# A change to a kernel

A Trainium2 kernel in Tile for eight cores. Each change is traced through the code before it is run; then its result is given, and at the end why.

## The inputs

From the reference program:

~~~python
kernel_name = 'mk_macaron_d2_jaxref_r8_5182d2'
~~~

The reference program's inputs, by name, type and shape, before any split over the cores:

~~~text
L0_attn_hidden_states: bfloat16 [2, 1024, 256]
L0_attn_Wq: bfloat16 [256, 256]
L0_attn_Wk: bfloat16 [256, 256]
L0_attn_Wv: bfloat16 [256, 256]
L0_attn_Wo: bfloat16 [256, 256]
L0_ffn_proj1: bfloat16 [1024, 256]
L0_ffn_proj1_bias: bfloat16 [1024]
L0_ffn_proj2: bfloat16 [256, 1024]
L0_ffn_proj2_bias: bfloat16 [256]
L0_ffn_gate_w: bfloat16 [256, 8]
L1_attn_Wq: bfloat16 [2048, 256]
L1_attn_Wk: bfloat16 [512, 256]
L1_attn_Wv: bfloat16 [512, 256]
L1_attn_Wo: bfloat16 [256, 2048]
L1_attn_bo: bfloat16 [256]
L1_ffn_W1: bfloat16 [6, 1024, 256]
L1_ffn_B1: bfloat16 [6, 1024]
L1_ffn_W2: bfloat16 [6, 256, 1024]
L1_ffn_B2: bfloat16 [6, 256]
L1_ffn_LN_G: bfloat16 [5, 256]
L1_ffn_LN_B: bfloat16 [5, 256]
~~~

## The kernel

This version passes the check below. Parts that the changes do not touch are left out, as marked.

~~~python
import numpy as np
import ml_dtypes
from contextlib import ExitStack
from concourse import mybir, bass
from concourse.masks import make_identity
dt = mybir.dt
AF = mybir.ActivationFunctionType
ALU = mybir.AluOpType
AX = mybir.AxisListType
BF = dt.bfloat16
F32 = dt.float32
EPS = 1e-5
BETA = 0.5
LO, HI = 1e-20, 1e20
def input_shard_spec():
    return {}
def _tables():
    t = np.arange(8)[:, None] + 8 * np.arange(128)[None, :]
    p = np.arange(128)
# ... lines 20 to 52 stand in the diff
            return pp.tile(shape, dtype, name="T", tag="T", bufs=2)
        def W(shape, dtype, tag, bufs=2):
            return wp.tile(shape, dtype, name=tag, tag=tag, bufs=bufs)
# ... lines 56 to 64 stand in the diff
        nc.scalar.dma_start(out=xb[:], in_=Xv[bass.ds(pida, 1)].rearrange("j p b d -> (j p) b d"))
        p1r = ap0.tile([1, 1024], BF, name="p1r")
# ... lines 67 to 93 stand in the diff
        G.memset(nhalf[:], -0.5)
        ones = cp.tile([128, 1], F32, name="ones")
        G.memset(ones[:], 1.0)
        stl = [cp.tile([128, 9], F32, name=f"st{k}") for k in range(4)]
        for k in range(4):
            V.memset(stl[k][:, 6:8], 0.0)
            V.memset(stl[k][:, 8:9], 256.0 * EPS)
        wz = ap0.tile([128, 512], BF, name="wz")
# ... lines 102 to 115 stand in the diff
        nb1 = [cp.tile([128, 256], BF, name=f"nb1_{b}") for b in range(2)]
        def ln_hat(src, nh=None):
            st = stl[cnt[0] % 4]
            cnt[0] += 1
            mv = W([128, 2], F32, "mv", 4)
            rs = W([128, 1], F32, "rs", 4)
            V.bn_stats(out=st[:, 0:6], in_=src)
            V.bn_aggr(out=mv[:], in_=st[:])
            G.tensor_tensor(out=rs[:], in0=mv[:, 1:2], in1=nhalf[:], op=ALU.pow)
            if nh is None:
                nh = W([128, 256], BF, "nh", 4)
            V.tensor_scalar(out=nh[:], in0=src, scalar1=mv[:, 0:1], scalar2=rs[:],
                            op0=ALU.subtract, op1=ALU.mult)
            return nh
        def to_T(nh, dst):
            evac(trans(nh), dst, None)
        def evac(tp, dst=None, off=BETA):
            if dst is None:
                dst = W([128, 2, 128], BF, "nT")[:]
            if off is None:
                V.tensor_copy(out=dst, in_=tp[:])
            else:
                V.tensor_scalar(out=dst, in0=tp[:], scalar1=off, scalar2=None, op0=ALU.add)
            return dst
        def trans(nh):
            tp = TP([128, 2, 128])
# ... lines 142 to 158 stand in the diff
            T.matmul(out=y[:], lhsT=idn[:], rhs=nb, start=True, stop=False)
            for hc in range(6):
                T.matmul(out=y[:], lhsT=hT[:, hc, :], rhs=w2[:, hc, :], start=False, stop=False)
            return y
        def mm2b(y, hT, w2):
            for hc in range(6, 8):
                T.matmul(out=y[:], lhsT=hT[:, hc, :], rhs=w2[:, hc, :], start=False, stop=hc == 7)
# ... lines 166 to 177 stand in the diff
            mm2b(y, hT, w2)
            post(t, y)
        def post_mid(i, nh_out=None, nb_out=None):
            def f(t, y):
                d = st_[t]
# ... lines 183 to 189 stand in the diff
                else:
                    add()
            return f
        def start1(t, src, nh_out=None, nb_out=None):
            d = st_[t]
# ... lines 195 to 201 stand in the diff
            return f
        def then(f, g):
            def h(t, y):
                f(t, y)
                g(t)
# ... lines 207 to 217 stand in the diff
            V.tensor_scalar(out=ok[:], in0=sums, scalar1=LO, scalar2=None, op0=ALU.is_gt)
            V.scalar_tensor_tensor(out=ok[:], in0=sums, scalar=HI, in1=ok[:], op0=ALU.is_lt, op1=ALU.mult)
            okr = W([128, 1], F32, "okr", 1)
            V.tensor_reduce(out=okr[:], in_=ok[:], axis=AX.X, op=ALU.add)
            f = TP([1, 1], F32)
            T.matmul(out=f[:], lhsT=okr[:], rhs=ones[:], start=True, stop=True)
            fi = W([1, 1], dt.int32, "fi", 1)
            V.tensor_copy(out=fi[:], in_=f[:])
            return fi
        def load_flag(fi, n):
            _, (v,) = nc.values_load_multi_w_load_instructions(
                fi[:], min_val=0, max_val=n * 128, skip_runtime_bounds_check_because="a count of n*128 flags")
# ... lines 230 to 240 stand in the diff
            V.tensor_scalar(out=sm, in0=sm, scalar1=mx[:], scalar2=None, op0=ALU.subtract)
            S.activation(out=p, in_=sm, func=AF.Exp, scale=scale)
            for half in range(2):
                tp = TP([128, 4, 128])
                for j in range(4):
                    T.transpose(out=tp[:, j, :], in_=p[:, (half * 4 + j) * 128:(half * 4 + j + 1) * 128],
                                identity=idn[:])
                V.tensor_copy(out=pt[:, half * 4:half * 4 + 4, :], in_=tp[:])
            c = Y([128, nd + 1])
            for kb in range(8):
                T.matmul(out=c[:], lhsT=pt[:, kb, :], rhs=vf[:, kb, :], start=kb == 0, stop=kb == 7)
            rc = W([128, 1], F32, "rcf", 1)
            V.reciprocal(out=rc[:], in_=c[:, nd:nd + 1])
            return c, rc
        def scratch(t0, t1, t2, t3, nd):
            fp = {"sm": t0.bitcast(F32), "kf": t1[:, 0:1024], "mneg": t1[:, 1024:2048],
                  "p": t2[:, 0:1024], "pt": t2[:, 1024:2048].rearrange("p (k f) -> p k f", f=128),
                  "qf": t3[:, 0:128], "cf": t3[:, 128:256],
                  "vf": t3[:, 256:256 + 8 * (nd + 1)].rearrange("p (k f) -> p k f", k=8)}
            V.tensor_scalar(out=fp["mneg"], in0=m01[:], scalar1=1.0, scalar2=3e38,
                            op0=ALU.subtract, op1=ALU.mult)
            return fp
        ap = ap0
        KG = ap.tile([128, 2, 8, 2, 128], BF, name="KG")
        VG = ap.tile([128, 2, 8, 272], BF, name="VG")
        P0 = [ap.tile([128, 16, 128], BF, name=f"P0_{k}") for k in range(8)]
# ... lines 267 to 273 stand in the diff
        wkR = ap.tile([128, 2, 256], BF, name="wkR")
        wqR = ap.tile([128, 2, 256], BF, name="wqR")
        for b in range(2):
            G.memset(va[b][:, :, 16:17], 1.0)
# ... lines 278 to 301 stand in the diff
        sel = ap0.tile([6, 6, 128], BF, name="sel")
        def prep_vec():
            gps = TP([128, 20])
            T.transpose(out=gps[:], in_=vecg[:], identity=idn[:20, :20])
            V.memset(gT[:, :, 0:1], 1.0)
            V.memset(lT[:, :, 0:1], -1.0 / 256.0)
            for k in range(2):
                V.tensor_copy(out=gT[:, k, 1:6], in_=gps[:, k:10:2])
                V.scalar_tensor_tensor(out=lT[:, k, 1:6], in0=gps[:, 10 + k:20:2], scalar=1.0 / BETA,
                                       in1=gT[:, k, 1:6], op0=ALU.mult, op1=ALU.subtract)
            V.tensor_scalar(out=lT[:, :, 1:6], in0=lT[:, :, 1:6], scalar1=1.0 / 256.0, scalar2=None, op0=ALU.mult)
            V.tensor_copy(out=Lm[:], in_=lT[:].rearrange("p k n -> p (k n)").unsqueeze(2).to_broadcast([128, 12, 128]))
            V.tensor_scalar(out=sel[:], in0=idn[0:6, 0:6].unsqueeze(2).to_broadcast([6, 6, 128]),
                            scalar1=1.0 / (256.0 * BETA), scalar2=None, op0=ALU.mult)
        def prep_blk(i):
            for half in range(2):
                sl = slice(half * 512, half * 512 + 512)
                aps = TP([128, 512], F32)
                for k in range(2):
                    T.matmul(out=aps[:], lhsT=Lm[:, 6 * k + i, :], rhs=W1T[i][:, k, sl], start=k == 0, stop=False)
                T.matmul(out=aps[:], lhsT=sel[:, i, :], rhs=b1r[:, sl], start=False, stop=True)
                for k in range(2):
                    V.scalar_tensor_tensor(out=W1T[i][:, k, sl], in0=W1T[i][:, k, sl], scalar=gT[:, k, i:i + 1],
# ... lines 325 to 337 stand in the diff
            V.tensor_tensor(out=t2[:], in0=ps[:, 2:4, :], in1=sinb, op=ALU.mult)
# ... lines 339 to 353 stand in the diff
                for a in range(8):
                    n += cc.remote_dma_broadcast_einops(
# ... lines 356 to 373 stand in the diff
                cc.wait_inc(cc.sems[2 * b + 1], incs[2 * b + 1], acquire=[VG[:, b]])
        table(AF.Exp)
# ... lines 376 to 383 stand in the diff
        nc.sync.dma_start(out=G_b[:], in_=ins["L1_ffn_LN_G"][:, :].partition_broadcast(128))
        LB1 = cp.tile([128, 5, 256], BF, name="LB1")
        nc.sync.dma_start(out=LB1[:], in_=ins["L1_ffn_LN_B"][:, :].partition_broadcast(128))
        for i in range(6):
            W2T.append(wT(ins["L1_ffn_W2"][i], 8, 256, f"W2T{i}"))
        wk1 = wT(ins["L1_attn_Wk"], 2, 512, "wk1")
        wv1 = wT(ins["L1_attn_Wv"], 2, 512, "wv1")
        wq1 = wT(ins["L1_attn_Wq"], 2, 2048, "wq1")
        wo1 = wT(ins["L1_attn_Wo"], 16, 256, "wo1")
        nc.sync.dma_start(out=m01[:], in_=full_d[bass.ds(pids, 1)].rearrange("j p f -> (j p) f"))
        bo_b = cp.tile([128, 256], BF, name="bo_b")
        nc.sync.dma_start(out=bo_b[:], in_=ins["L1_attn_bo"][:].partition_broadcast(128))
        B2_0 = cp.tile([128, 256], BF, name="B2_0")
        xc, xd = xt[1], xt[2]
        def wo0(b):
            cT = W([128, 2, 128], BF, "nT")
            to_T(ctx0[:, b], cT[:])
            y = Y([128, 256])
# ... lines 402 to 431 stand in the diff
            V.reciprocal(out=rc[:], in_=sums0[:, b, :])
            V.tensor_tensor(out=ctx0[:, b].rearrange("p (h e) -> p h e", e=16), in0=Cv[:, :, 0:16],
                            in1=rc[:].unsqueeze(2).to_broadcast([128, 16, 16]), op=ALU.mult)
            if b == 0:
                G.tensor_copy(out=B2_0[:], in_=B2_b[:, 0, :])
                G.tensor_tensor(out=LB1[:], in0=LB1[:], in1=B2_b[:, 1:6, :], op=ALU.add)
            wo0(b)
            start0(b, xc[b])
            if b == 0:
                ready(0)
        fi = flag_branch(sums0[:].rearrange("p b h -> p (b h)"), 32)
        table(AF.Gelu)
        def ffn0_pair(other):
            fin = then(resid(xd, xc), lambda t: start1(t, xd[t], nh1, nb1))
            half_step(0, p1T, p2T, fin, other)
            half_step(1, p1T, p2T, fin)
        ffn0_pair(lambda: ready(1))
        v = load_flag(fi, 32)
        with tc.If(v != 32 * 128, preferred_fallthrough_block=False):
            fp = scratch(*[P0[k][:].rearrange("p h q -> p (h q)") for k in range(4)], 16)
            with tc.For_i(0, 2) as lb:
                with tc.For_i(0, 2) as ld:
# ... lines 454 to 461 stand in the diff
                        V.tensor_scalar(out=ctx0[:, bass.ds(lb, 1), bass.ds((ld * 8 + lh) * 16, 16)]
                                        .rearrange("p b e -> p (b e)"), in0=c[:, 0:16],
                                        scalar1=rcf[:], scalar2=None, op0=ALU.mult)
            for b in range(2):
                wo0(b)
            for b in range(2):
                start0(b, xc[b])
                ready(b)
            ffn0_pair(None)
        es0.close()
        xe, xf = xt[0], xt[1]
        ap = cp
        es1 = ExitStack()
        ap = es1.enter_context(tc.sbuf_pool(name="a1", bufs=1))
        KG = ap.tile([128, 2, 8, 4, 128], BF, name="K1G")
        VG = ap.tile([128, 2, 8, 516], BF, name="V1G")
        RO, RS = [], []
        o = 0
        for kb in range(8):
            RO.append(o)
            RS.append(4 * (128 - 32 * (kb // 2)))
            o += RS[-1]
        NP = 3
        P1 = [ap.tile([128, o], BF, name=f"P1_{k}") for k in range(NP)]
        va = [ap.tile([128, 4, 129], BF, name=f"va1_{b}") for b in range(2)]
        nT2 = ap.tile([128, 2, 2, 128], BF, name="nT2")
        kT = [ap.tile([128, 4, 128], BF, name=f"k1T{b}") for b in range(2)]
        Q1 = ap.tile([128, 4, 2, 128, 4], BF, name="Q1")
        KB = ap.tile([128, 2, 4, 8, 8, 16], BF, name="KB1")
# ... lines 491 to 519 stand in the diff
                incs.append(cc.remote_dma_broadcast_einops(
                    KG[:, b], kT[b][:], remote_sem=cc.sems[2 * b], repeat="R p b f -> S p R b f"))
                n = 0
                for a in range(8):
                    n += cc.remote_dma_broadcast_einops(
                        VG[:, b, a, :], va[b][16 * a:16 * a + 16].rearrange("p h e -> p (h e)"),
                        remote_sem=cc.sems[2 * b + 1], repeat="R r f -> S (R r) f")
                incs.append(n)
            for b in range(2):
                G.memset(va[b][:, :, 128:129], 1.0)
            with tc.manual_schedule(engines=ALL):
                restore()
                ready(0)
                fin = then(resid(xe, xd), lambda t: st_[t].update(nh=ln_hat(xe[t])))
                for i in range(6):
                    pf = post_mid(i) if i < 5 else fin
                    half_step(0, W1T[i], W2T[i], pf, lambda: ready(1))
                    half_step(1, W1T[i], W2T[i], pf,
                              (lambda: ready(0)) if i < 5 else (lambda: to_T(st_[0]["nh"], nT2[:, :, 0, :])))
            kv1(0)
            send1(0)
            to_T(st_[1]["nh"], nT2[:, :, 1, :])
# ... lines 542 to 545 left out
            for k in range(NP):
                for kb in range(1, 8, 2):
                    G.memset(P1[k][:, RO[kb]:RO[kb] + 64], 0.0)
            for b in range(2):
                cc.wait_inc(cc.sems[2 * b], incs[2 * b], acquire=[KG[:, b]])
                cc.wait_inc(cc.sems[2 * b + 1], incs[2 * b + 1], acquire=[VG[:, b]])
        table(AF.Exp)
        def wo1f(b):
            xp = W([128, 256], F32, "xp")
            V.tensor_tensor(out=xp[:], in0=xe[b], in1=bo_b[:], op=ALU.add)
            y = Y([128, 256])
            for h in range(16):
                T.matmul(out=y[:], lhsT=cT1[:, h // 4, b, :, h % 4], rhs=wo1[:, h, :],
                         start=h == 0, stop=h == 15)
            V.tensor_tensor(out=xf[b], in0=y[:], in1=xp[:], op=ALU.add)
        for b in range(2):
            for kv in range(4):
                V.tensor_copy(out=KB[:, b, kv].rearrange("p k R r -> p R k r"),
                              in_=KG[:, b, :, kv, :].rearrange("p R (k r) -> p R k r", r=16))
            for kv in range(4):
                u = b * 4 + kv
# ... lines 567 to 579 stand in the diff
                for mm in range(2):
                    C = Y([128, 2, 129])
                    for mi in range(2):
                        m = mm * 2 + mi
                        for kb in range(2 * m + 2):
                            o = RO[kb] + (m - kb // 2) * 128
                            T.matmul(out=C[:, mi, :], lhsT=P[:, o:o + 128],
                                     rhs=VG[:, b, kb, 129 * kv:129 * kv + 129],
                                     start=kb == 0, stop=kb == 2 * m + 1)
                    V.tensor_copy(out=sums1[:, u, 2 * mm:2 * mm + 2], in_=C[:, :, 128])
                    V.reciprocal(out=rc[:, 2 * mm:2 * mm + 2], in_=sums1[:, u, 2 * mm:2 * mm + 2])
                    V.tensor_tensor(out=ctx[:, 2 * mm:2 * mm + 2, :], in0=C[:, :, 0:128],
                                    in1=rc[:, 2 * mm:2 * mm + 2].unsqueeze(2).to_broadcast([128, 2, 128]),
                                    op=ALU.mult)
                tp = TP([128, 4, 128])
                for m in range(4):
                    T.transpose(out=tp[:, m, :], in_=ctx[:, m, :], identity=idn[:])
                V.tensor_copy(out=cT1[:, kv, b].rearrange("p q g -> p (q g)"),
# ... lines 598 to 600 left out
            if b == 0:
                ready(0)
        fi = flag_branch(sums1[:].rearrange("p b h -> p (b h)"), 32)
        table(AF.Gelu)
        def blk0_pair(other):
            half_step(0, W1T[0], W2T[0], post_mid(0, nh1, nb1), other)
            half_step(1, W1T[0], W2T[0], post_mid(0, nh1, nb1))
        blk0_pair(lambda: ready(1))
        v = load_flag(fi, 32)
        with tc.If(v != 32 * 128, preferred_fallthrough_block=False):
            fp = scratch(*[P1[k][:, 0:2048] for k in range(3)], KG[:, 0].rearrange("p a b c -> p (a b c)"), 128)
            with tc.For_i(0, 2) as lb:
                with tc.For_i(0, 4) as lk:
                    V.tensor_copy(out=fp["kf"], in_=KB[:, bass.ds(lb, 1), bass.ds(lk, 1)]
                                  .rearrange("p b d k R r -> p (b d k R r)"))
                    V.tensor_copy(out=fp["vf"], in_=VG[:, bass.ds(lb, 1), :, bass.ds(lk * 129, 129)]
                                  .rearrange("p b k e -> p (b k) e"))
                    with tc.For_i(0, 4) as lg:
                        V.tensor_copy(out=fp["qf"], in_=Q1[:, bass.ds(lk, 1), bass.ds(lb, 1), :, bass.ds(lg, 1)]
                                      .rearrange("p k b q g -> p (k b q g)"))
                        c, rcf = safe_head(fp, 1.0, 128)
                        V.tensor_scalar(out=fp["cf"], in0=c[:, 0:128], scalar1=rcf[:], scalar2=None, op0=ALU.mult)
                        tp = TP([128, 128])
                        T.transpose(out=tp[:], in_=fp["cf"], identity=idn[:])
                        V.tensor_copy(out=cT1[:, bass.ds(lk, 1), bass.ds(lb, 1), :, bass.ds(lg, 1)]
# ... lines 626 to 628 left out
            for b in range(2):
                start1(b, xf[b])
                ready(b)
# ... lines 632 to 634 left out
        fpool = esf.enter_context(tc.sbuf_pool(name="fin", bufs=1))
# ... lines 636 to 638 left out
        with tc.collective(replica_groups=GRP, shared_outs=[OG[0][:], OG[1][:]], sems=2) as cc:
            with tc.manual_schedule(engines=ALL):
                restore()
                ready(0)
                for i in range(1, 6):
                    pf = post_mid(i) if i < 5 else resid([o_[:] for o_ in ob], xf)
                    half_step(0, W1T[i], W2T[i], pf, lambda: ready(1))
                    half_step(1, W1T[i], W2T[i], pf, (lambda: ready(0)) if i < 5 else None)
            for b in range(2):
                inc = cc.remote_dma_broadcast_einops(OG[b][:], ob[b][:], remote_sem=cc.sems[b],
                                                     repeat="R p f -> S p R f")
# ... lines 650 to 653 left out
~~~

## The check

Each version is built for the chip and then run in the instruction-level simulator with its race detector on. The run must end, and the outputs must be finite and agree with the reference within bounds. A version can fail by a data race, a semaphore race, a deadlock, NaN or inf, wrong values, a read of memory that it has not written, or a refusal by the build. The simulator fills memory that was never written with NaN and refuses most reads of bytes that still belong to an earlier tile. Tile gives a tile its slot at its first write; tiles of one tag take their slots in the order in which the code first writes them, while other ready work may be reordered; a deadlock over slots is found when the kernel is built.

## Change 1, to the kernel above

~~~diff
--- before.py
+++ after.py
@@ -20,33 +20,40 @@
     inv = 1.0 / (10000.0 ** (np.arange(0, 16, 2, dtype=np.float64) / 16.0))
     ang = t[:, None, :] * inv[p % 8][None, :, None]
     sgn = np.where(p % 16 < 8, -1.0, 1.0)[None, :, None]
-    cs = np.stack([np.cos(ang), np.sin(ang) * sgn], axis=2).astype(np.float32)
+    cs = np.concatenate([np.cos(ang), np.sin(ang) * sgn], axis=2).astype(np.float32)
     R, r = p // 16, p % 16
     q = np.arange(16)
     c = np.arange(8)
     m = (8 * r + R)[None, :, None] <= (8 * q[None, None, :] + c[:, None, None])
-    mk = m.astype(ml_dtypes.bfloat16)
+    neg = np.zeros((8, 128, 128), np.float32)
+    for g in range(4):
+        neg[:, 32 * g:32 * g + 16, :] = np.where(m, 0.0, -1e30).transpose(0, 2, 1)
+    eye = np.tile((p[:, None] % 32 == q[None, :]).astype(np.float32), (8, 1, 4))
+    hm = np.concatenate([p[:, None] // 16 == c[None, :], (p[:, None] // 16) % 2 == np.arange(2)[None, :]],
+                        axis=1).astype(np.float32)
     key = (128 * np.arange(8)[:, None, None] + 8 * np.arange(16)[None, None, :]
            + np.arange(8)[None, :, None]).reshape(-1)
     full = (key[None, None, :] <= t[:, :, None]).astype(ml_dtypes.bfloat16)
-    hm = (p[:, None] // 16 == np.arange(8)[None, :]).astype(np.float32)
-    return cs, mk, full, hm
+    f32 = np.concatenate([cs, np.tile(hm, (8, 1, 1))], axis=2)
+    b16 = np.concatenate([m, neg, eye], axis=2).astype(ml_dtypes.bfloat16)
+    tab = np.concatenate([f32, np.ascontiguousarray(b16).view(np.float32)], axis=2)
+    return np.ascontiguousarray(tab), full
 def kernel(tc, ins, outs):
     nc = tc.nc
     out = outs[0]
     V, S, G, T = nc.vector, nc.scalar, nc.gpsimd, nc.tensor
-    cs_np, mk_np, full_np, hm_np = _tables()
-    cs_d = nc.inline_tensor(cs_np, name="rope_cs")
-    mk_d = nc.inline_tensor(mk_np, name="diag_mask")
+    tab_np, full_np = _tables()
+    tab_d = nc.inline_tensor(tab_np, name="tables")
     full_d = nc.inline_tensor(full_np, name="full_mask")
-    hm_d = nc.inline_tensor(hm_np, name="head_mask")
     GRP = [list(range(8))]
     with tc.sbuf_pool(name="const", bufs=1) as cp, \
             tc.sbuf_pool(name="work", bufs=2) as wp, \
             tc.psum_pool(name="psum", bufs=1) as pp, \
             tc.manual_schedule(engines={mybir.EngineType.Pool}):
-        def A(shape, dtype=F32):
-            return pp.tile(shape, dtype, name="A", tag="A", bufs=4)
+        def A2():
+            return pp.tile([128, 2, 512], F32, name="A", tag="A", bufs=2)
+        def A2v():
+            return A2()[:].rearrange("p a (c f) -> p (a c) f", f=128)
         def Y(shape, dtype=F32):
             return pp.tile(shape, dtype, name="Y", tag="Y", bufs=2)
         def TP(shape, dtype=BF):
@@ -56,9 +63,9 @@
         es0 = ExitStack()
         ap0 = es0.enter_context(tc.sbuf_pool(name="a0", bufs=1))
         pida = nc.scalar.partition_id()
-        def wT(src, kt, cols, nm, pool=cp):
+        def wT(src, kt, cols, nm, pool=cp, eng=None):
             t_ = pool.tile([128, kt, cols], BF, name=nm)
-            nc.sync.dma_start_transpose(out=t_[:], in_=src[:, :])
+            (eng or nc.sync).dma_start_transpose(out=t_[:], in_=src[:, :])
             return t_
         xb = ap0.tile([128, 2, 256], BF, name="xb")
         Xv = ins["L0_attn_hidden_states"].rearrange("b (p j) d -> j p b d", j=8)
@@ -67,27 +74,27 @@
         nc.scalar.dma_start(out=p1r[:], in_=ins["L0_ffn_proj1_bias"].rearrange("(a p) -> a p", a=1))
         b2p = cp.tile([128, 256], BF, name="b2p")
         nc.scalar.dma_start(out=b2p[:], in_=ins["L0_ffn_proj2_bias"][:].partition_broadcast(128))
-        cs = ap0.tile([128, 2, 128], F32, name="cs")
-        nc.scalar.dma_start(out=cs[:], in_=cs_d[bass.ds(pida, 1)].rearrange("j p a f -> (j p) a f"))
-        mk = cp.tile([128, 16], BF, name="mk")
-        nc.scalar.dma_start(out=mk[:], in_=mk_d[bass.ds(pida, 1)].rearrange("j p f -> (j p) f"))
-        hm = cp.tile([128, 8], F32, name="hm")
-        nc.scalar.dma_start(out=hm[:], in_=hm_d[:, :])
+        tab = cp.tile([128, 370], F32, name="tab")
+        nc.scalar.dma_start(out=tab[:], in_=tab_d[bass.ds(pida, 1)].rearrange("j p f -> (j p) f"))
+        cs = tab[:, 0:256].rearrange("p (a f) -> p a f", a=2)
+        hm = tab[:, 256:266]
+        mk = tab[:, 266:274].bitcast(BF)
+        mneg = tab[:, 274:338].bitcast(BF)
+        eye = tab[:, 338:370].bitcast(BF).rearrange("p (h q) -> p h q", q=16)
         def table(func):
             tc.keep_in_program_order(S.preload_act_table(func))
         table(AF.Gelu)
         p1T = wT(ins["L0_ffn_proj1"], 2, 1024, "p1T")
         p2T = wT(ins["L0_ffn_proj2"], 8, 256, "p2T")
-        wkT = wT(ins["L0_attn_Wk"], 2, 256, "wkT", ap0)
-        wvT = wT(ins["L0_attn_Wv"], 2, 256, "wvT", ap0)
-        wqT = wT(ins["L0_attn_Wq"], 2, 256, "wqT", ap0)
-        woT = wT(ins["L0_attn_Wo"], 2, 256, "woT", ap0)
+        wkT = wT(ins["L0_attn_Wk"], 2, 256, "wkT", ap0, nc.scalar)
+        wvT = wT(ins["L0_attn_Wv"], 2, 256, "wvT", ap0, nc.scalar)
+        wqT = wT(ins["L0_attn_Wq"], 2, 256, "wqT", ap0, nc.scalar)
         vecg = ap0.tile([20, 128], BF, name="vecg")
         nc.sync.dma_start(out=vecg[0:10], in_=ins["L1_ffn_LN_G"].rearrange("n (a p) -> (n a) p", p=128))
         nc.sync.dma_start(out=vecg[10:20], in_=ins["L1_ffn_LN_B"].rearrange("n (a p) -> (n a) p", p=128))
         b1r = ap0.tile([6, 1024], BF, name="b1r")
         nc.sync.dma_start(out=b1r[:], in_=ins["L1_ffn_B1"][:, :])
-        W1T = [wT(ins["L1_ffn_W1"][0], 2, 1024, "W1T0")]
+        W1T = [wT(ins["L1_ffn_W1"][i], 2, 1024, f"W1T{i}") for i in range(3)]
         idn = cp.tile([128, 128], BF, name="idn")
         make_identity(nc, idn[:])
         nhalf = cp.tile([128, 1], F32, name="nhalf")
@@ -102,14 +109,13 @@
         V.memset(wz[:], 0.0)
         def warm(n, lhsT=None):
             for _ in range(n):
-                T.matmul(out=A([128, 512])[:], lhsT=wz[:, 0:128] if lhsT is None else lhsT, rhs=wz[:],
+                T.matmul(out=A2()[:, 0, :], lhsT=wz[:, 0:128] if lhsT is None else lhsT, rhs=wz[:],
                          start=True, stop=True)
-        warm(14)
-        Lc = ap0.tile([128, 128], BF, name="Lc")
-        V.memset(Lc[:], -1.0 / 256.0)
-        selc = ap0.tile([1, 128], BF, name="selc")
-        V.memset(selc[:], 1.0 / (256.0 * BETA))
+        warm(10)
+        onr = ap0.tile([1, 128], BF, name="onr")
+        V.memset(onr[:], 1.0)
         cnt = [0]
+        POST = []
         x0 = [xb[:, 0, :], xb[:, 1, :]]
         xt = [[cp.tile([128, 256], F32, name=f"x{k}_{b}")[:] for b in range(2)] for k in range(3)]
         nh1 = [cp.tile([128, 256], BF, name=f"nh1_{b}") for b in range(2)]
@@ -142,17 +148,18 @@
             for k in range(2):
                 T.transpose(out=tp[:, k, :], in_=nh[:, k * 128:(k + 1) * 128], identity=idn[:])
             return tp
-        def mm1(nT, w1):
+        def mm1(nT, w1, brow=None):
             hT = W([128, 8, 128], BF, "hT", 3)
-            for half in range(2):
-                ps = A([128, 4, 128])
-                for j in range(4):
-                    hc = half * 4 + j
-                    for k in range(2):
-                        T.matmul(out=ps[:, j, :], lhsT=w1[:, k, hc * 128:(hc + 1) * 128], rhs=nT[:, k, :],
-                                 start=k == 0, stop=k == 1)
-                for j in range(0, 4, 2):
-                    S.activation(out=hT[:, 4 * half + j:4 * half + j + 2, :], in_=ps[:, j:j + 2, :], func=AF.Gelu)
+            ps = A2v()
+            for hc in range(8):
+                for k in range(2):
+                    T.matmul(out=ps[:, hc, :], lhsT=w1[:, k, hc * 128:(hc + 1) * 128], rhs=nT[:, k, :],
+                             start=k == 0, stop=k == 1 and brow is None)
+                if brow is not None:
+                    T.matmul(out=ps[:, hc, :], lhsT=brow[:, hc * 128:(hc + 1) * 128], rhs=onr[:],
+                             start=False, stop=True)
+                if hc % 2 == 1:
+                    S.activation(out=hT[:, hc - 1:hc + 1, :], in_=ps[:, hc - 1:hc + 1, :], func=AF.Gelu)
             return hT
         def mm2a(hT, w2, nb):
             y = Y([128, 256])
@@ -166,12 +173,12 @@
         st_ = [{}, {}]
         def ready(t):
             d = st_[t]
-            d["nT"] = evac(trans(d["nh"]))
+            d["nT"] = evac(trans(d["nh"]), None, d["off"])
             if d.get("nbl") is not None:
                 d.pop("nbl")()
         def half_step(t, w1, w2, post, other=None):
             d = st_[t]
-            hT = mm1(d["nT"], w1)
+            hT = mm1(d["nT"], w1, p1r if w1 is p1T else None)
             y = mm2a(hT, w2, d["nb"])
             if other is not None:
                 other()
@@ -183,7 +190,7 @@
                 nh = ln_hat(y[:], None if nh_out is None else nh_out[t])
                 nb = W([128, 256], BF, "nb", 4) if nb_out is None else nb_out[t]
                 V.tensor_tensor(out=nb[:], in0=nh[:], in1=G_b[:, i, :], op=ALU.mult)
-                d["nh"], d["nb"] = nh, nb[:]
+                d.update(nh=nh, nb=nb[:], off=BETA)
                 add = lambda: V.tensor_tensor(out=nb[:], in0=nb[:], in1=LB1[:, i, :], op=ALU.add)
                 if nb_out is None:
                     d["nbl"] = add
@@ -195,7 +202,7 @@
             nh = ln_hat(src, None if nh_out is None else nh_out[t])
             nb = W([128, 256], BF, "nb", 4) if nb_out is None else nb_out[t]
             V.tensor_tensor(out=nb[:], in0=nh[:], in1=B2_0[:], op=ALU.add)
-            d["nh"], d["nb"] = nh, nb[:]
+            d.update(nh=nh, nb=nb[:], off=BETA)
         def resid(dst, src):
             def f(t, y):
                 V.scalar_tensor_tensor(out=dst[t], in0=y[:], scalar=0.5, in1=src[t], op0=ALU.mult, op1=ALU.add)
@@ -207,11 +214,11 @@
             return h
         def start0(t, src):
             d = st_[t]
-            d["nh"], d["nb"] = ln_hat(src), b2p[:]
+            d.update(nh=ln_hat(src), nb=b2p[:], off=None)
         def restore():
             for t in range(2):
                 st_[t].clear()
-                st_[t].update(nh=nh1[t], nb=nb1[t][:])
+                st_[t].update(nh=nh1[t], nb=nb1[t][:], off=BETA)
         ALL = {mybir.EngineType.PE, mybir.EngineType.Activation, mybir.EngineType.DVE}
         def flag_branch(sums, n):
             ok = W([128, n], F32, "ok", 1)
@@ -230,11 +237,11 @@
             return v
         def safe_head(fp, scale, nd):
             sm, p, pt, qf, kf, vf = (fp[k] for k in ("sm", "p", "pt", "qf", "kf", "vf"))
+            ps = A2()
             for half in range(2):
-                ps = A([128, 512])
                 sl = slice(half * 512, half * 512 + 512)
-                T.matmul(out=ps[:], lhsT=qf, rhs=kf[:, sl], start=True, stop=True)
-                V.tensor_tensor(out=sm[:, sl], in0=ps[:], in1=m01[:, sl], op=ALU.mult)
+                T.matmul(out=ps[:, half, :], lhsT=qf, rhs=kf[:, sl], start=True, stop=True)
+                V.tensor_tensor(out=sm[:, sl], in0=ps[:, half, :], in1=m01[:, sl], op=ALU.mult)
             V.tensor_tensor(out=sm, in0=sm, in1=fp["mneg"], op=ALU.add)
             mx = W([128, 1], F32, "mx", 1)
             V.tensor_reduce(out=mx[:], in_=sm, axis=AX.X, op=ALU.max)
@@ -267,7 +274,7 @@
         va = [ap.tile([128, 16, 17], BF, name=f"va{b}") for b in range(2)]
         kT = [ap.tile([128, 2, 128], BF, name=f"kT{b}") for b in range(2)]
         nTa = [ap.tile([128, 2, 128], BF, name=f"nTa{b}") for b in range(2)]
-        qe = ap.tile([128, 2, 16, 128], BF, name="qe")
+        qe = ap.tile([128, 2, 2, 2, 128], BF, name="qe")
         KB = ap.tile([128, 2, 2, 8, 8, 16], BF, name="KB")
         sums0 = ap.tile([128, 2, 16], F32, name="sums0")
         ctx0 = ap.tile([128, 2, 256], BF, name="ctx0")
@@ -278,24 +285,11 @@
         for kb in range(1, 6):
             G.memset(P0[kb][:, :, 0:16 * kb], 0.0)
         xa = xt[0]
-        for t in range(2):
-            start0(t, x0[t])
-        for half in range(2):
-            sl = slice(half * 512, half * 512 + 512)
-            aps = Y([128, 512])
-            for k in range(2):
-                T.matmul(out=aps[:], lhsT=Lc[:], rhs=p1T[:, k, sl], start=k == 0, stop=False)
-            T.matmul(out=aps[:], lhsT=selc[:], rhs=p1r[:, sl], start=False, stop=True)
-            for k in range(2):
-                V.tensor_tensor(out=p1T[:, k, sl], in0=p1T[:, k, sl], in1=aps[:], op=ALU.add)
-        ready(0)
-        half_step(0, p1T, p2T, resid(xa, x0), lambda: ready(1))
-        half_step(1, p1T, p2T, resid(xa, x0))
         for dst, src in ((wkR, wkT), (wqR, wqT)):
             d4 = dst[:].rearrange("p k (h t e) -> p (k h) t e", t=2, e=8)
             s4 = src[:].rearrange("p k (h t e) -> p (k h) t e", t=2, e=8)
             for tw in range(2):
-                G.tensor_copy(out=d4[:, :, tw, :], in_=s4[:, :, 1 - tw, :])
+                POST.append((d4[:, :, tw, :], s4[:, :, 1 - tw, :]))
         gT = cp.tile([128, 2, 6], F32, name="gT")
         lT = cp.tile([128, 2, 6], F32, name="lT")
         Lm = ap0.tile([128, 12, 128], BF, name="Lm")
@@ -325,13 +319,13 @@
                                            in1=aps[:], op0=ALU.mult, op1=ALU.add)
         cosb = cs[:, 0, :].unsqueeze(1).to_broadcast([128, 2, 128])
         sinb = cs[:, 1, :].unsqueeze(1).to_broadcast([128, 2, 128])
-        def rope_proj(w, wr, nT, dst):
-            ps = A([128, 4, 128])
+        def rope_mm(w, wr, nT, ps):
             for i, ww in enumerate((w, wr)):
                 for d in range(2):
                     for k in range(2):
                         T.matmul(out=ps[:, i * 2 + d, :], lhsT=ww[:, k, d * 128:(d + 1) * 128],
                                  rhs=nT[:, k, :], start=k == 0, stop=k == 1)
+        def rope_dve(ps, dst):
             t1 = W([128, 2, 128], F32, "rt1")
             t2 = W([128, 2, 128], F32, "rt2")
             V.tensor_tensor(out=t1[:], in0=ps[:, 0:2, :], in1=cosb, op=ALU.mult)
@@ -339,15 +333,7 @@
             V.tensor_tensor(out=dst, in0=t1[:], in1=t2[:], op=ALU.add)
         with tc.collective(replica_groups=GRP, shared_outs=[KG[:], VG[:]], sems=4) as cc:
             incs = []
-            for b in range(2):
-                nh = ln_hat(xa[b])
-                to_T(nh, nTa[b][:])
-                rope_proj(wkT, wkR, nTa[b], kT[b][:])
-                ps = Y([128, 256])
-                for k in range(2):
-                    T.matmul(out=ps[:], lhsT=nTa[b][:, k, :], rhs=wvT[:, k, :], start=k == 0, stop=k == 1)
-                S.copy(out=va[b][:, :, 0:16], in_=ps[:].rearrange("p (h e) -> p h e", e=16))
-            for b in range(2):
+            def send0(b):
                 incs.append(cc.remote_dma_broadcast_einops(
                     KG[:, b], kT[b][:], remote_sem=cc.sems[2 * b], repeat="R p b f -> S p R b f"))
                 n = 0
@@ -356,18 +342,44 @@
                         VG[:, b, a, :], va[b][16 * a:16 * a + 16].rearrange("p h e -> p (h e)"),
                         remote_sem=cc.sems[2 * b + 1], repeat="R r f -> S (R r) f")
                 incs.append(n)
+            def kv0(b):
+                to_T(st_[b]["nh"], nTa[b][:])
+                ps = A2v()
+                rope_mm(wkT, wkR, nTa[b], ps)
+                pv = ps[:, 4:6, :].rearrange("p a f -> p (a f)")
+                for k in range(2):
+                    T.matmul(out=pv, lhsT=nTa[b][:, k, :], rhs=wvT[:, k, :], start=k == 0, stop=k == 1)
+                S.copy(out=va[b][:, :, 0:16], in_=pv.rearrange("p (h e) -> p h e", e=16))
+                rope_dve(ps, kT[b][:])
+            def q0(b):
+                ps = A2v()
+                rope_mm(wqT, wqR, nTa[b], ps)
+                q_ = W([128, 2, 128], BF, "q")
+                rope_dve(ps, q_[:])
+                for v_ in range(2):
+                    V.tensor_scalar(out=qe[:, b, :, v_, :], in0=q_[:], scalar1=hm[:, 8 + v_:9 + v_], scalar2=None,
+                                    op0=ALU.mult)
+            with tc.manual_schedule(engines=ALL):
+                for t in range(2):
+                    start0(t, x0[t])
+                for o_, i_ in POST:
+                    G.tensor_copy(out=o_, in_=i_)
+                ready(0)
+                fin = then(resid(xa, x0), lambda t: st_[t].update(nh=ln_hat(xa[t])))
+                half_step(0, p1T, p2T, fin, lambda: ready(1))
+                h1 = mm1(st_[1]["nT"], p1T, p1r)
+                prep_vec()
+                kv0(0)
+                send0(0)
+                y = mm2a(h1, p2T, b2p[:])
+                mm2b(y, h1, p2T)
+                fin(1, y)
+                kv0(1)
+                send0(1)
+                for b in range(2):
+                    q0(b)
             for kb in range(6, 8):
                 G.memset(P0[kb][:, :, 0:16 * kb], 0.0)
-            for b in range(2):
-                q_ = W([128, 2, 128], BF, "q")
-                rope_proj(wqT, wqR, nTa[b], q_[:])
-                for h in range(8):
-                    dst = qe[:, b].rearrange("p (d h) q -> p d h q", d=2)[:, :, h, :]
-                    if h % 2 == 0:
-                        V.tensor_scalar(out=dst, in0=q_[:], scalar1=hm[:, h:h + 1], scalar2=None, op0=ALU.mult)
-                    else:
-                        S.activation(out=dst, in_=q_[:], func=AF.Identity, scale=hm[:, h:h + 1])
-            prep_vec()
             prep_blk(0)
             for b in range(2):
                 cc.wait_inc(cc.sems[2 * b], incs[2 * b], acquire=[KG[:, b]])
@@ -376,8 +388,9 @@
         m01 = cp.tile([128, 1024], BF, name="m01")
         pids = nc.sync.partition_id()
         W2T = []
-        for i in range(1, 6):
+        for i in range(3, 6):
             W1T.append(wT(ins["L1_ffn_W1"][i], 2, 1024, f"W1T{i}"))
+        woT = wT(ins["L0_attn_Wo"], 2, 256, "woT", ap0)
         B2_b = ap0.tile([128, 6, 256], BF, name="B2_b")
         nc.sync.dma_start(out=B2_b[:], in_=ins["L1_ffn_B2"][:, :].partition_broadcast(128))
         G_b = cp.tile([128, 5, 256], BF, name="G_b")
@@ -402,30 +415,45 @@
             for k in range(2):
                 T.matmul(out=y[:], lhsT=cT[:, k, :], rhs=woT[:, k, :], start=k == 0, stop=k == 1)
             V.tensor_tensor(out=xc[b], in0=y[:], in1=xa[b], op=ALU.add)
-        PREP = {(0, 3): 1, (0, 6): 2, (1, 0): 3, (1, 2): 4, (1, 4): 5}
+        PREP = {(0, 0): 1, (0, 1): 2, (0, 2): 3, (0, 4): 4, (1, 0): 5}
+        KGRP = ((0,), (1,), (2,), (3,), (4, 5), (6, 7))
         for b in range(2):
             for d in range(2):
                 V.tensor_copy(out=KB[:, b, d].rearrange("p k R r -> p R k r"),
                               in_=KG[:, b, :, d, :].rearrange("p R (k r) -> p R k r", r=16))
             C = Y([128, 272])
-            for kb in range(8):
-                if (b, kb) in PREP:
+            for kbs in KGRP:
+                if (b, kbs[0]) in PREP:
                     with tc.high_priority(offset=-400):
-                        prep_blk(PREP[(b, kb)])
-                n = 128 - 16 * kb
-                hu = 4 if kb < 4 else 8
-                for u in range(16 // hu):
-                    ps = A([128, hu, n])
-                    T.matmul(out=ps[:], lhsT=KB[:, b, (u * hu) // 8, kb].rearrange("p R r -> p (R r)"),
-                             rhs=qe[:, b, u * hu:(u + 1) * hu, 16 * kb:128], start=True, stop=True)
-                    S.activation(out=P0[kb][:, u * hu:(u + 1) * hu, 16 * kb:128], in_=ps[:],
-                                 func=AF.Exp, scale=0.25)
-                dg = P0[kb][:, :, 16 * kb:16 * kb + 16]
-                V.tensor_tensor(out=dg, in0=dg, in1=mk[:].unsqueeze(1).to_broadcast([128, 16, 16]), op=ALU.mult)
-                for h in range(16):
-                    T.matmul(out=C[:, 17 * h:17 * h + 17], lhsT=P0[kb][:, h, :],
-                             rhs=VG[:, b, kb, 17 * h:17 * h + 17],
-                             start=(kb == 0 and h == 0), stop=(kb == 7 and h == 15))
+                        prep_blk(PREP[(b, kbs[0])])
+                pa = [A2(), A2()]
+                off = 0
+                for kb in kbs:
+                    n = 128 - 16 * kb
+                    for d in range(2):
+                        for g in range(4):
+                            rows = slice(32 * g, 32 * g + 32)
+                            T.matmul(out=pa[g // 2][:, g % 2, off + 2 * d * n:off + 2 * d * n + 2 * n],
+                                     lhsT=KB[rows, b, d, kb].rearrange("p R r -> p (R r)"),
+                                     rhs=qe[rows, b, d, :, 16 * kb:128], start=d == 0 and off == 0, stop=False,
+                                     skip_group_check=True)
+                    for g in range(4):
+                        rows = slice(32 * g, 32 * g + 32)
+                        o_ = pa[g // 2][:, g % 2, off:off + 4 * n].rearrange("p (h q) -> p h q", q=n)[:, :, 0:16]
+                        T.matmul(out=o_, lhsT=mneg[rows, :], rhs=eye[rows], start=False, stop=True,
+                                 skip_group_check=True)
+                    for i in range(2):
+                        S.activation(out=P0[kb][:, 8 * i:8 * i + 8, 16 * kb:128]
+                                     .rearrange("p (g h) q -> p g h q", g=2),
+                                     in_=pa[i][:, :, off:off + 4 * n].rearrange("p g (h q) -> p g h q", q=n),
+                                     func=AF.Exp, scale=0.25)
+                    off += 4 * n
+                for kb in kbs:
+                    for h in range(16):
+                        hp = (h % 8) // 2 * 4 + h // 8 * 2 + h % 2
+                        T.matmul(out=C[:, 17 * h:17 * h + 17], lhsT=P0[kb][:, hp, :],
+                                 rhs=VG[:, b, kb, 17 * h:17 * h + 17],
+                                 start=(kb == 0 and h == 0), stop=(kb == 7 and h == 15))
             Cv = C[:].rearrange("p (h e) -> p h e", e=17)
             V.tensor_copy(out=sums0[:, b, :], in_=Cv[:, :, 16])
             rc = W([128, 16], F32, "rc")
@@ -454,8 +482,11 @@
                     V.tensor_copy(out=fp["kf"], in_=KB[:, bass.ds(lb, 1), bass.ds(ld, 1)]
                                   .rearrange("p b d k R r -> p (b d k R r)"))
                     with tc.For_i(0, 8) as lh:
-                        V.tensor_copy(out=fp["qf"], in_=qe[:, bass.ds(lb, 1), bass.ds(ld * 8 + lh, 1), :]
-                                      .rearrange("p b h q -> p (b h q)"))
+                        qv = [qe[:, bass.ds(lb, 1), bass.ds(ld, 1), v_, :].rearrange("p b d q -> p (b d q)")
+                              for v_ in range(2)]
+                        V.tensor_tensor(out=fp["qf"], in0=qv[0], in1=qv[1], op=ALU.add)
+                        V.tensor_tensor(out=fp["qf"], in0=fp["qf"],
+                                        in1=hm[:, bass.ds(lh, 1)].to_broadcast([128, 128]), op=ALU.mult)
                         V.tensor_copy(out=fp["vf"], in_=VG[:, bass.ds(lb, 1), :, bass.ds((ld * 8 + lh) * 17, 17)]
                                       .rearrange("p b k e -> p (b k) e"))
                         c, rcf = safe_head(fp, 0.25, 16)
@@ -491,29 +522,29 @@
         sums1 = ap.tile([128, 8, 4], F32, name="sums1")
         cT1 = ap.tile([128, 4, 2, 128, 4], BF, name="cT1")
         def kv1(b):
-            ps = A([128, 4, 128])
+            ps = A2v()
             for j in range(4):
                 for k in range(2):
                     T.matmul(out=ps[:, j, :], lhsT=wk1[:, k, j * 128:(j + 1) * 128], rhs=nT2[:, k, b, :],
                              start=k == 0, stop=k == 1)
-            V.tensor_copy(out=kT[b][:], in_=ps[:])
-            ps = A([128, 4, 128])
+            V.tensor_copy(out=kT[b][:], in_=ps[:, 0:4, :])
+            pv = ps[:, 4:8, :].rearrange("p a f -> p (a f)")
             for k in range(2):
-                T.matmul(out=ps[:], lhsT=nT2[:, k, b, :], rhs=wv1[:, k, :], start=k == 0, stop=k == 1)
-            S.copy(out=va[b][:, :, 0:128], in_=ps[:])
+                T.matmul(out=pv, lhsT=nT2[:, k, b, :], rhs=wv1[:, k, :], start=k == 0, stop=k == 1)
+            S.copy(out=va[b][:, :, 0:128], in_=ps[:, 4:8, :])
         def q1(b):
-            for kv in range(4):
-                ps = A([128, 4, 128])
-                for g in range(4):
-                    h = kv * 4 + g
+            for kp in range(2):
+                ps = A2v()
+                for h in range(8):
                     for k in range(2):
-                        T.matmul(out=ps[:, g, :], lhsT=wq1[:, k, h * 128:(h + 1) * 128], rhs=nT2[:, k, b, :],
-                                 start=k == 0, stop=k == 1)
-                dst = Q1[:, kv, b].rearrange("p q g -> p g q")
-                if kv % 2 == 0:
-                    S.copy(out=dst, in_=ps[:])
-                else:
-                    V.tensor_copy(out=dst, in_=ps[:])
+                        T.matmul(out=ps[:, h, :], lhsT=wq1[:, k, (kp * 8 + h) * 128:(kp * 8 + h + 1) * 128],
+                                 rhs=nT2[:, k, b, :], start=k == 0, stop=k == 1)
+                for i in range(2):
+                    dst = Q1[:, 2 * kp + i, b].rearrange("p q g -> p g q")
+                    if i == 0:
+                        S.copy(out=dst, in_=ps[:, 0:4, :])
+                    else:
+                        V.tensor_copy(out=dst, in_=ps[:, 4:8, :])
         with tc.collective(replica_groups=GRP, shared_outs=[KG[:], VG[:]], sems=4) as cc:
             incs = []
             def send1(b):
@@ -567,13 +598,15 @@
                 P = P1[u % NP]
                 for kb in range(8):
                     n = 4 * (128 - 16 * kb)
-                    ps = A([128, n])
-                    T.matmul(out=ps[:], lhsT=KB[:, b, kv, kb].rearrange("p R r -> p (R r)"),
+                    if kb % 2 == 0:
+                        pa = A2()
+                    ps = pa[:, kb % 2, 0:n]
+                    T.matmul(out=ps, lhsT=KB[:, b, kv, kb].rearrange("p R r -> p (R r)"),
                              rhs=Q1[:, kv, b, 16 * kb:128, :], start=True, stop=True)
                     o = RO[kb] + 64 * (kb % 2)
-                    S.activation(out=P[:, o:o + n], in_=ps[:], func=AF.Exp)
+                    S.activation(out=P[:, o:o + n], in_=ps, func=AF.Exp)
                     dg = P[:, o:o + 64].rearrange("p (q g) -> p q g", g=4)
-                    V.tensor_tensor(out=dg, in0=dg, in1=mk[:].unsqueeze(2).to_broadcast([128, 16, 4]),
+                    V.tensor_tensor(out=dg, in0=dg, in1=mk.unsqueeze(2).to_broadcast([128, 16, 4]),
                                     op=ALU.mult)
                 ctx = W([128, 4, 128], BF, "ctx1")
                 rc = W([128, 4], F32, "rc1")
~~~

### Trace

1. Hunks in order.
 - `_tables`: one packed table `tab` replaces cs, mk and hm, and adds `neg` and `eye`.
 - PSUM tag A: 4 one-bank slots become 2 slots of [128,2,512].
 - `wT` gains `eng`; wkT, wvT, wqT move to the scalar queue, W1T0-2 load early, woT late.
 - L0 FFN: folding into p1T removed; a bias matmul with `p1r` and `onr`; an `off` field per state.
 - qe becomes [128,2,2,2,128]; K, V, Q projections move under `manual_schedule(engines=ALL)` inside the collective, as do the `POST` copies and sends.
 - L0 attention: K=32 row-group matmuls, mask added in PSUM, P0 permuted by `hp`, `PREP` rekeyed.
 - Fallback qf; L1 kv1, q1 and score tiles on A2.

2. Table layout. `cs` concatenates two (8,128,128) arrays into 256 columns; `hm` has 8+2 = 10, so f32 ends at 266. The bf16 part is 16+128+64 = 208 elements, 104 words; 266+104 = 370, the tile width. Slices: mk 266:274 is 16 bf16, mneg 274:338 is 128, eye 338:370 is 64. All agree, and the names are bound after the DMA that fills `tab`.

3. PSUM budget. A2 is 4 KiB per partition, two banks; 2 slots give 4 banks, Y 2, T 2: all eight. `A2v` splits 1024 columns into 8 blocks of 128; blocks 0-3 are bank 0, 4-7 bank 1.

4. Do the repeated `start` flags in `mm1` destroy sums? For each hc: k=0 start, k=1, the bias, stop; only then the next hc clears the bank's bits. Data stays and finished blocks receive no further adds, so this closes. `brow` is [1,128] and `onr` [1,128] of ones, so each token gets its hidden bias.

5. Is the L0 state consistent? `start0` sets off=None, so `evac` copies plainly, and p1T is no longer altered. Both uses of p1T pass p1r, through `w1 is p1T` or explicitly. `start1`, `post_mid` and `restore` set BETA for the folded W1T. p1r and onr live in ap0, and the last use of p1T in `ffn0_pair` precedes `es0.close()`.

6. Two transposing queues: SP (p1T, p2T, W1T and, later, woT, W2T, wk1, wv1, wq1, wo1) and ACT (wkT, wvT, wqT). The Trainium skill's DMA page says two transposing streams in flight together silently corrupt both. The kernel places no wait, but Tile serializes crossbar transposes across streams, and against remote sends. If they are scheduled in traced order, ACT waits for p2T, then SP's W1T0 waits for wqT; neither depends on a Gelu, so no cycle. Remote arrivals during a transpose are a hazard the check is not shown to model.

7. Manual order in the collective, first trips. Pool: pow(0), pow(1), four POST copies, pow for fin(0), send0(0), pow for fin(1), send0(1). send0(0) needs kT[0] and va[0], from PE, ACT and DVE work that precedes fin(1) on every queue. kv0(0) needs wkR, written by POST before it on Pool. PE: transposes(0), mm1(0), mm2a, transposes(1), mm2b, mm1(1), prep_vec, kv0(0), mm2 for 1, kv0(1), q0. DVE reads prep_vec's gps before the `to_T` copy, so tag T's slots free in order.

8. A-slot turns there: mm1(0) first, mm1(1) second, kv0(0) reuses the first after its Gelus, kv0(1) the second, q0(0) follows kv0(0). Each release is by earlier ACT or DVE instructions. In kv0 rope occupies blocks 0-3 (bank 0, DVE) and pv blocks 4-5 (bank 1, ACT), so those two readers do not meet in a bank.

9. Semaphore counts: send0(0) appends K then V counts, send0(1) likewise, so `incs[2*b]` and `incs[2*b+1]` still match `cc.sems[2*b]` and `cc.sems[2*b+1]`. The ones column of va is set by `G.memset(va[b][:, :, 16:17], 1.0)` earlier.

10. Row groups: could two row tiles write one bank? The PSUM page says different row tiles may not. `pa[g // 2][:, g % 2, ...]` sends g=0,1,2,3 to four separate banks, and the mask matmul for g uses the same rows and bank. A slot's next tile waits for the activations that read it, which themselves follow the last mask matmul. This closes.

11. Bits and columns. kb=0: n=128; d=0 writes 0:256 with start, d=1 writes 256:512 without. The first clears the whole bank's bits, all quadrants since M=128, so d=1 overwrites. The mask then finds bits set on its 4×16 columns and adds. Group (4,5): kb=4 uses 0:256, kb=5 has off=256, n=48, 256:448, start False; those bits are still clear, so it overwrites. Last group: 32 gives 128 columns, 16 gives 64, ending at 192. The ACT read of kb=4 and PE write of kb=5 share banks; Tile orders same-bank accesses of two engines.

12. Mask values. neg rows 32g..32g+15 hold the transposed mask; eye selects p%32==q, and rows 16-31 are zero in both. Result at [key,h,q] is 0 or about -1e30. After scale 0.25, Exp gives 0, not NaN.

13. Head order. Within a bank columns run (d,v,q); P0 entry is 4g+2d+v. For h=13: d=1, h%8=5, g=2, v=1, giving 11; `hp` gives 8+2+1 = 11. h=0 gives 0, h=15 gives 15. qe's mask `hm[:, 8+v]` is (p//16)%2==v, isolating head 2g+v in each 32 rows. VG and C keep natural h, so sums0 and ctx0 keep their order. All 16 entries from column 16kb are written, and earlier columns were zeroed by the memsets.

14. PREP keys (0,0),(0,1),(0,2),(0,4),(1,0) all occur as group heads, so blocks 1-5 are each folded exactly once, block 0 before. W1T3-5 come from DMAs issued ahead of the loop; woT is bound before `wo0` runs.

15. Fallback: qv[0]+qv[1] restores q, then `hm[:, bass.ds(lh, 1)]` selects one head; widths are 128. L1: kb pairs take banks 0 and 1 with n at most 512; kv1 and q1 read 0:4 and 4:8, one bank each, and each bank's readers are single engines.

16. SBUF: qe shrinks by 6 KiB in ap0; cp gains roughly 1.4 KiB. Phase 1, from printed tiles, is near 200 KiB of about 208, over 5 KiB clear as far as the lines show. `skip_group_check` is unproven by the printed code.

17. No fault follows from the steps. The riskiest new access is four row groups writing concurrently with shared accumulation; it closes at `pa[g // 2][:, g % 2, ...]` with `start=d == 0 and off == 0`. The forecast is a pass, residual risk lying in the builder or in the manual order.

Verdict before the run: it passes the check (chance of passing: 80 in 100).

### Result

The version passed the check.

## Why change 1 passed

A near version produced NaN or inf:

~~~text
concourse.bass_interp.WorkerFailure: Worker process crashed during simulation: 1 (exit code 1), 2 (exit code 1), 3 (exit code 1), 4 (exit code 1), 5 (exit code 1), 6 (exit code 1), 7 (exit code 1), 8 (exit code 1)
Worker 1 raised bass_rust.NonfiniteError: tables has 144 nan elements, 0.15202702702702703%
(The other workers' errors are in this exception's `raised`, and on stderr.)
~~~

From that version to this one:

~~~diff
--- before.py
+++ after.py
@@ -37,5 +37,5 @@
     f32 = np.concatenate([cs, np.tile(hm, (8, 1, 1))], axis=2)
     b16 = np.concatenate([m, neg, eye], axis=2).astype(ml_dtypes.bfloat16)
-    tab = np.concatenate([f32.view(np.uint16), b16.view(np.uint16)], axis=2).view(ml_dtypes.bfloat16)
+    tab = np.concatenate([f32, np.ascontiguousarray(b16).view(np.float32)], axis=2)
     return np.ascontiguousarray(tab), full
 def kernel(tc, ins, outs):
@@ -75,11 +75,11 @@
         b2p = cp.tile([128, 256], BF, name="b2p")
         nc.scalar.dma_start(out=b2p[:], in_=ins["L0_ffn_proj2_bias"][:].partition_broadcast(128))
-        tab = cp.tile([128, 740], BF, name="tab")
+        tab = cp.tile([128, 370], F32, name="tab")
         nc.scalar.dma_start(out=tab[:], in_=tab_d[bass.ds(pida, 1)].rearrange("j p f -> (j p) f"))
-        cs = tab[:, 0:512].bitcast(F32).rearrange("p (a f) -> p a f", a=2)
-        hm = tab[:, 512:532].bitcast(F32)
-        mk = tab[:, 532:548]
-        mneg = tab[:, 548:676]
-        eye = tab[:, 676:740].rearrange("p (h q) -> p h q", q=16)
+        cs = tab[:, 0:256].rearrange("p (a f) -> p a f", a=2)
+        hm = tab[:, 256:266]
+        mk = tab[:, 266:274].bitcast(BF)
+        mneg = tab[:, 274:338].bitcast(BF)
+        eye = tab[:, 338:370].bitcast(BF).rearrange("p (h q) -> p h q", q=16)
         def table(func):
             tc.keep_in_program_order(S.preload_act_table(func))
~~~

The packed table is the easiest place to break. It carries fp32 words (cos, sin, head masks) and bf16 words in one DRAM tensor, so one declared dtype must describe bits of the other kind.

The near version declared it bf16 and its message reads `tables has 144 nan elements, 0.15202702702702703%`. 144 / 0.0015202702 = 94720 = 128 × 740, exactly one core's row of that bf16 table. Likely the DMA into `tab` was the checked read; the message names the tensor, not the instruction. The low halves of fp32 cosines and sines are arbitrary mantissa bits, and some have all eight bf16 exponent bits set with a nonzero fraction, which reads as NaN.

This version writes `np.ascontiguousarray(b16).view(np.float32)` and `cp.tile([128, 370], F32, name="tab")`. The fp32 part is read as itself. Each bf16 pair becomes one fp32 whose top half, exponent included, is a finite bf16: 0, 1 or about -1e30. So no word can be NaN or inf. `.bitcast(BF)` then gives mk, mneg and eye their own bits back.

The deciding rule: values are judged in the dtype of the view through which an instruction or a DMA reads them. The DMA into `tab` reads `tab_d` with no bitcast, so there it is the tensor's declared dtype. A plain same-dtype copy moves the same bytes either way, so harm on a chip is not indicated; not run.

The trace in hindsight. Step 2 decided it only in part: it recounted the layout (266 + 104 = 370) but never asked whether the packed bits are finite in the dtype through which the DMA reads them, which is the risk that the near version met. Recounted: `hp` for h=13 is 8+2+1 = 11; group (4,5) ends at 448, group (6,7) at 192; `qe` shrinks from 8 KiB to 2 KiB; `tab` against the old mk and hm adds 1416 bytes in `cp`, before padding.

Step 16's "near 200 KiB" was an estimate without a sum. The result settles that the build accepts the space and `skip_group_check`, and that the manual order ends. It does not settle step 6's remote arrivals during a transpose on a chip.

To carry over. When tables of different dtypes are packed into one tensor, check that every word is finite in the dtype of each view through which it is read, which is the declared dtype where the read takes no bitcast: bf16 pairs viewed as fp32 stay finite if the high half is finite, while fp32 halves viewed as bf16 may be NaN.
